# A change to a kernel

A Trainium2 kernel in Tile for eight cores. Each change is traced through the code before it is run; then its result is given, and at the end why.

## The inputs

From the reference program:

~~~python
kernel_name = 'mk_adaln_ffn_d2_seqx_r8_2c241c'
~~~

The reference program's inputs, by name, type and shape, before any split over the cores:

~~~text
x: bfloat16 [32, 128, 128]
cond_1024: bfloat16 [32, 128]
L0_ffn_W_gate: bfloat16 [128, 8]
L0_ffn_W1: bfloat16 [8, 128, 512]
L0_ffn_b1: bfloat16 [8, 512]
L0_ffn_W2: bfloat16 [8, 512, 128]
L0_ffn_b2: bfloat16 [8, 128]
L1_cond_w_W: bfloat16 [256, 256]
L1_cond_w_b: bfloat16 [256]
L1_cond_wx_W: bfloat16 [128, 128]
L1_cond_wx_b: bfloat16 [128]
L1_cond_wh_W: bfloat16 [128, 128]
L1_cond_wh_b: bfloat16 [128]
L1_ffn_router_w: bfloat16 [8, 128]
L1_ffn_w_fc: bfloat16 [8, 512, 128]
L1_ffn_w_proj: bfloat16 [8, 128, 512]
L1_ffn_shared_fc: bfloat16 [512, 128]
L1_ffn_shared_proj: bfloat16 [128, 512]
~~~

## The kernel

This version passes the check below.

~~~python
import bisect
import concourse.bass as bass
from concourse import mybir
AF = mybir.ActivationFunctionType
ALU = mybir.AluOpType
AX = mybir.AxisListType
f32 = mybir.dt.float32
bf16 = mybir.dt.bfloat16
f16 = mybir.dt.float16
ET = mybir.EngineType
S = 128
NB = 4
E8 = 8
L0T = [8, 8, 16, 32, 32, 32]
L1T = [32, 32, 32, 16, 8, 8]
STEP = 1189.0
LAT = 260.0
def input_shard_spec():
    return {
        "x": (("core_a", "core_b", "hbm"), None, None),
        "cond_1024": (("core_a", "core_b", "hbm"), None),
    }
class Op:
    __slots__ = ("eng", "dur", "fn", "deps", "start", "fin")
    def __init__(self, eng, dur, fn, deps=()):
        self.eng, self.dur, self.fn, self.deps = eng, dur, fn, [d for d in deps if d is not None]
        self.start = self.fin = None
class Timeline:
    def __init__(self):
        self.iv = []
    def fit(self, t, dur):
        i = bisect.bisect_left(self.iv, (t, t))
        if i > 0 and self.iv[i - 1][1] > t:
            t = self.iv[i - 1][1]
        while i < len(self.iv) and self.iv[i][0] < t + dur:
            t = max(t, self.iv[i][1])
            i += 1
        return t
    def add(self, a, b):
        bisect.insort(self.iv, (a, b))
class Sched:
    def __init__(self):
        self.tl = {e: Timeline() for e in ("pe", "act", "dve", "pool", "sp")}
        self.ops = []
        self.banks = {}
    def put(self, op, t):
        for d in op.deps:
            t = max(t, d.fin + (LAT if d.eng != op.eng else (130.0 if op.eng not in ("pe", "act") else 0.0)))
        t = self.tl[op.eng].fit(t, op.dur)
        op.start, op.fin = t, t + op.dur
        self.tl[op.eng].add(op.start, op.fin)
        self.ops.append(op)
        return op
    def fixed(self, op, t):
        op.start, op.fin = t, t + op.dur
        self.tl[op.eng].add(op.start, op.fin)
        self.ops.append(op)
        return op
    def late(self, op, t):
        op.start, op.fin = t, t + op.dur
        self.ops.append(op)
        return op
    def reserve(self, eng, a, b):
        self.tl[eng].add(a, b)
    def job(self, names, ops, t):
        best = None
        for nm in names:
            bk = self.banks.setdefault(nm, [])
            t0 = t
            gaps = [(-1e18, bk[0][0])] if bk else [(-1e18, 1e18)]
            for i in range(len(bk)):
                gaps.append((bk[i][1], bk[i + 1][0] if i + 1 < len(bk) else 1e18))
            for g0, g1 in gaps:
                tt = max(t0, g0 + LAT)
                if tt >= g1:
                    continue
                sim = {}
                cur = {}
                ok = True
                for op in ops:
                    s = tt
                    for d in op.deps:
                        f = sim[id(d)] if id(d) in sim else d.fin
                        s = max(s, f + (LAT if d.eng != op.eng else (130.0 if op.eng not in ("pe", "act") else 0.0)))
                    s = max(s, cur.get(op.eng, 0))
                    s = self.tl[op.eng].fit(s, op.dur)
                    sim[id(op)] = s + op.dur
                    cur[op.eng] = s + op.dur
                    if s + op.dur + LAT > g1:
                        ok = False
                        break
                if ok:
                    if best is None or s + op.dur < best[0]:
                        best = (s + op.dur, nm, tt)
                    break
        _, nm, tt = best
        prev = {}
        for op in ops:
            if op.eng in prev:
                op.deps.append(prev[op.eng])
            prev[op.eng] = op
            self.put(op, tt)
        bisect.insort(self.banks[nm], (min(o.start for o in ops), max(o.fin for o in ops)))
        return nm
def kernel(tc, ins, outs):
    nc = tc.nc
    out = outs[0]
    import contextlib
    with contextlib.ExitStack() as st:
        cp = st.enter_context(tc.sbuf_pool(name="c", bufs=1))
        pp = st.enter_context(tc.psum_pool(name="ps", bufs=1))
        def sb(name, shape, dt):
            return cp.tile(shape, dt, name=name)
        pe, act, dve, pool, sp = nc.tensor, nc.scalar, nc.vector, nc.gpsimd, nc.sync
        xo = sb("xo", [128, 4, 128], bf16)
        cb = sb("cb", [128, 4, 128], bf16)
        c4 = sb("c4", [4, 128], bf16)
        Wg = sb("Wg", [128, 8], bf16)
        b1 = sb("b1", [8, 512], bf16)
        b2 = sb("b2", [8, 128], bf16)
        W1 = sb("W1", [128, 8, 512], bf16)
        W2 = sb("W2", [128, 8, 512], bf16)
        Wx = sb("Wx", [128, 256], bf16)
        Wr = sb("Wr", [128, 256], bf16)
        wx = sb("wx", [128, 128], bf16)
        wh = sb("wh", [128, 128], bf16)
        bia = sb("bia", [1, 512], bf16)
        FCn = sb("FCn", [128, 9, 512], bf16)
        PJn = sb("PJn", [128, 9, 512], bf16)
        rw = sb("rw", [8, 128], bf16)
        If = sb("If", [128, 128], f32)
        Ib = sb("Ib", [128, 128], bf16)
        Ih = sb("Ih", [128, 128], f16)
        I8 = sb("I8", [128, 128], bf16)
        onesh = sb("onesh", [128, 512], f16)
        Dm = sb("Dm", [8, 8, 512], f16)
        dum = sb("dum", [128, 2], f32)
        D0a = sb("D0a", [128, 4, 2], f32)
        Zt = sb("Zt", [128, 4], f32)
        Hc = sb("Hc", [128, 4], f32)
        D0b = sb("D0b", [128, 4, 6], f32)
        D1b = sb("D1b", [128, 4, 6], f32)
        def bank(name):
            return pp.tile([128, 512], f32, name=name)
        ph, po, pc = bank("ph"), bank("po"), bank("pc")
        BK = {n: bank(n) for n in ("b0", "b1k", "b2k", "ya", "oa")}
        KW = dict(start=False, stop=True, skip_group_check=True)
        K1 = dict(start=True, stop=True, skip_group_check=True)
        prod = sb("prod", [128, 4, 128], f32)
        lg = sb("lg", [128, 4], f32)
        lga = sb("lga", [128, 8, 4], f32)
        cap = ins["cond_1024"][:, :]
        xT = sb("xT", [128, 128, 4], bf16)
        gx = sb("gx", [128, 4, 8], f32)
        r8 = sb("r8", [128, 4, 8], f32)
        rd = sb("rd", [128, 4, 8], f32)
        rT = sb("rT", [128, 8], bf16)
        nrT = sb("nrT", [128, 8], bf16)
        nWr = sb("nWr", [128, 256], bf16)
        nwh = sb("nwh", [128, 128], bf16)
        HS = sb("HS", [128, 129, 4, 6], f16)
        BIG = sb("BIG", [128, 4], f32)
        nH0 = sb("nH0", [128, 4], f32)
        sc = 1.0 / float(128.0 ** 0.5)
        ENG = {ET.PE, ET.Activation, ET.DVE, ET.Pool, ET.SP}
        st.enter_context(tc.manual_schedule(engines=ENG))
        if True:
            sp.dma_start(out=xo[:], in_=ins["x"][:, :, :].rearrange("b t d -> t b d"))
            act.dma_start(out=cb[:], in_=bass.AP(cap.tensor, cap.offset, [[0, 128], [128, 4], [1, 128]]))
            act.dma_start(out=Wg[:], in_=ins["L0_ffn_W_gate"][:, :])
            act.dma_start(out=c4[:], in_=cap)
            dve.memset(dum[:], 0.0)
            act.activation(dum[:, 0:1], dum[:, 1:2], AF.Exp)
            def ldW1(h):
                es = slice(4 * h, 4 * h + 4)
                sp.dma_start(out=W1[:, es, :], in_=ins["L0_ffn_W1"][es, :, :].rearrange("e d h -> d e h"))
            sp.dma_start(out=Wr[:], in_=ins["L1_cond_w_W"][128:256, :])
            ldW1(0)
            sp.dma_start(out=b1[:], in_=ins["L0_ffn_b1"][:, :])
            sp.dma_start(out=b2[:], in_=ins["L0_ffn_b2"][:, :])
            pool.memset(If[:], 0.0)
            pool.affine_select(out=If[:], in_=If[:], compare_op=ALU.not_equal, fill=1.0, base=0,
                               pattern=[[-1, 128]], channel_multiplier=1)
            dve.memset(onesh[:], 1.0)
            dve.memset(D0a[:], 0.0)
            dve.memset(D0b[:], 0.0)
            dve.memset(D1b[:], 0.0)
            dve.memset(D0b[:, :, 2], -1.0)
            dve.memset(D0b[:, :, 3], 1.0)
            dve.tensor_copy(Ib[:], If[:])
            pool.tensor_copy(Ih[:], If[:])
            pool.dma_start(out=bia[:, 0:256], in_=ins["L1_cond_w_b"][:].unsqueeze(0))
            pool.dma_start(out=bia[:, 256:384], in_=ins["L1_cond_wx_b"][:].unsqueeze(0))
            pool.dma_start(out=bia[:, 384:512], in_=ins["L1_cond_wh_b"][:].unsqueeze(0))
            dve.tensor_scalar(I8[:], If[:], 8.0, None, ALU.mult)
            for b in range(4):
                dve.scalar_tensor_tensor(prod[:, b, :], xo[:, b, :], sc, cb[:, b, :], ALU.mult, ALU.mult, accum_out=lg[:, b:b + 1])
            for b in range(4):
                pe.matmul(BK["b0"][:, 128 * b:128 * b + 128], xo[:, b, :], Ib[:], start=(b == 0), stop=True, skip_group_check=True)
            act.copy(xT[:].rearrange("p t b -> p b t"), BK["b0"][:].rearrange("p (b t) -> p b t", b=4))
            for b in range(4):
                pe.matmul(BK["b1k"][:, 8 * b:8 * b + 8], xT[:, :, b], Wg[:], start=(b == 0), stop=True, skip_group_check=True)
            pe.matmul(BK["b2k"][:, 128:132], c4[:], Ib[0:4, 0:4], **K1)
            for i in range(3):
                pe.matmul(BK["oa"][:], onesh[:, 0:128], onesh[:], **K1)
            pe.matmul(ph[:], bia[:, 0:128], onesh[0:1, :], **K1)
            pe.matmul(po[:], bia[:, 128:256], onesh[0:1, :], **K1)
            pe.matmul(pc[:, 0::2], bia[:, 384:512], onesh[0:1, 0:256], **K1)
            pe.matmul(pc[:, 1::2], bia[:, 256:384], onesh[0:1, 0:256], **KW)
            for i in range(3):
                pe.matmul(BK["oa"][:], onesh[:, 0:128], onesh[:], **K1)
        with tc.collective(replica_groups=[list(range(8))], shared_outs=[lga[:]], sems=1) as cc:
            (recv,) = cc.sems
            inc = cc.remote_dma_broadcast_einops(lga[:], lg[:], remote_sem=recv, repeat="R p f -> S p R f")
            pool.memset(W1[0:1, 4, 0:1], 0.0)
            pool.memset(W2[0:1, 0, 0:1], 0.0)
            pool.memset(W2[0:1, 4, 0:1], 0.0)
            ldW1(1)
            for h in range(2):
                es = slice(4 * h, 4 * h + 4)
                sp.dma_start(out=W2[:, es, :].rearrange("p e (k d) -> p e k d", k=4),
                             in_=ins["L0_ffn_W2"][es, :, :].rearrange("e (p k) d -> p e k d", k=4))
            sp.dma_start(out=wh[:], in_=ins["L1_cond_wh_W"][:, :])
            sp.dma_start(out=Wx[:], in_=ins["L1_cond_w_W"][0:128, :])
            sp.dma_start(out=wx[:], in_=ins["L1_cond_wx_W"][:, :])
            sp.dma_start(out=rw[:], in_=ins["L1_ffn_router_w"][:, :])
            sp.dma_start(out=FCn[:, 0:8, :].rearrange("p e (k d) -> p e k d", k=4),
                         in_=ins["L1_ffn_w_fc"][:, :, :].rearrange("e (p k) d -> p e k d", k=4))
            sp.dma_start(out=FCn[:, 8, :].rearrange("p (k d) -> p k d", k=4),
                         in_=ins["L1_ffn_shared_fc"][:, :].rearrange("(p k) d -> p k d", k=4))
            sp.dma_start(out=PJn[:, 0:8, :], in_=ins["L1_ffn_w_proj"][:, :, :].rearrange("e d h -> d e h"))
            sp.dma_start(out=PJn[:, 8, :], in_=ins["L1_ffn_shared_proj"][:, :])
            cc.wait_inc(recv, 16, acquire=[lga[:]])
        nmx = sb("nmx", [128, 1], f32)
        ea = sb("ea", [128, 32], f32)
        eo = sb("eo", [128, 4], f32)
        Z = sb("Z", [128, 1], f32)
        rZ = sb("rZ", [128, 1], f32)
        w = sb("w", [128, 4], f32)
        g = sb("g", [128, 4, 8], f32)
        gd = sb("gd", [128, 4, 8], f32)
        ge = sb("ge", [128, 4, 8], f32)
        gu = sb("gu", [128, 4, 8], f32)
        gs = sb("gs", [128, 4], f32)
        gr = sb("gr", [128, 4], f32)
        gw = sb("gw", [128, 4, 8], f32)
        rd2 = sb("rd2", [128, 4, 8], f32)
        m = sb("m", [128, 4, 8], f16)
        wm = sb("wm", [128, 4, 8], f16)
        mT = sb("mT", [8, 128, 4], f16)
        if True:
            dve.tensor_copy(gx[:], BK["b1k"][:, 0:32].rearrange("p (b e) -> p b e", e=8))
            for b in range(4):
                dve.max(r8[:, b, :], gx[:, b, :])
            dve.tensor_tensor(rd[:], gx[:], r8[:, :, 0:1].to_broadcast([128, 4, 8]), ALU.subtract)
            dve.tensor_tensor(rd2[:], gx[:], r8[:, :, 1:2].to_broadcast([128, 4, 8]), ALU.subtract)
            dve.tensor_reduce(nmx[:], lga[:].rearrange("p r b -> p (r b)"), AX.X, ALU.max, negate=True)
            dve.tensor_copy(Hc[:], BK["b2k"][:, 128:132])
            dve.tensor_scalar(nH0[:], Hc[:], -1.0, None, ALU.mult)
            dve.tensor_copy(HS[:, 0, :, 3], Hc[:])
            dve.tensor_tensor(BIG[:], nH0[:], Hc[:], ALU.max)
            dve.tensor_tensor(HS[:, 0, :, 5], HS[:, 0, :, 3], Hc[:], ALU.subtract)
            dve.tensor_scalar(D1b[:, :, 2], BIG[:], 1.0, 49152.0, ALU.max, ALU.mult)
            dve.tensor_scalar(D1b[:, :, 3], D1b[:, :, 2], -1.0, None, ALU.mult)
            act.activation(eo[:], lg[:], AF.Exp, bias=nmx[:])
            act.activation(ea[:], lga[:].rearrange("p r b -> p (r b)"), AF.Exp, bias=nmx[:], accum_out=Z[:])
            dve.tensor_tensor(gd[:], rd[:], eo[:].unsqueeze(2).to_broadcast([128, 4, 8]), ALU.mult)
            dve.reciprocal(rZ[:], Z[:])
            dve.tensor_scalar(w[:], eo[:], rZ[:], None, ALU.mult)
            act.activation(ge[:], gd[:], AF.Exp, scale=rZ[:])
            act.activation(dum[:, 0:1], dum[:, 1:2], AF.Sigmoid)
            for b in range(4):
                dve.scalar_tensor_tensor(gu[:, b, :], rd2[:, b, :], 0.0, ge[:, b, :], ALU.is_ge, ALU.mult, accum_out=gs[:, b:b + 1])
            dve.reciprocal(gr[:], gs[:])
            dve.tensor_tensor(gw[:], gu[:], w[:].unsqueeze(2).to_broadcast([128, 4, 8]), ALU.mult)
            dve.tensor_tensor(m[:], gu[:], gr[:].unsqueeze(2).to_broadcast([128, 4, 8]), ALU.mult)
            dve.tensor_tensor(wm[:], gw[:], gr[:].unsqueeze(2).to_broadcast([128, 4, 8]), ALU.mult)
            T0 = L0T[0]
            for b in range(4):
                pe.matmul(BK["ya"][0:8, T0 * b:T0 * b + T0], m[:, b, :], Ih[:, 0:T0], start=(b == 0), stop=True, skip_group_check=True)
            act.copy(mT[:, 0:T0, :].rearrange("p t b -> p b t"), BK["ya"][0:8, 0:4 * T0].rearrange("p (b t) -> p b t", b=4))
            def fD0():
                dve.tensor_tensor(Dm[:, :, 0:4 * T0], mT[:, 0:T0, :].rearrange("p t b -> p (t b)").unsqueeze(1).to_broadcast([8, 8, 4 * T0]),
                                  If[0:8, 0:8].unsqueeze(2).to_broadcast([8, 8, 4 * T0]), ALU.mult)
            act.mul(nWr[:], Wr[:], -1.0)
            act.mul(nwh[:], wh[:], -1.0)
        sc_ = Sched()
        x1h = sb("x1h", [128, 128, 4], bf16)
        x1l = sb("x1l", [128, 128, 4], bf16)
        GEN = ["b0", "b1k", "b2k"]
        NM0, NM1 = 4 * max(L0T), 4 * max(L1T)
        SET0 = [(sb(f"MV_{i}", [128, 8 * NM0], f16), sb(f"H0_{i}", [128, 32 * NM0], f16)) for i in range(2)]
        SET1 = [(sb(f"HB_{i}", [128, NM1], f16), sb(f"H2_{i}", [128, 36 * NM1], bf16), sb(f"YM_{i}", [128, 8, 128], bf16)) for i in range(2)]
        def mmd(ncol):
            return max(28.0, 2.0 + 0.84 * ncol)
        def l0_chunk(t0, T, tmin, prev=None, par=0):
            if prev is not None:
                tmin = max(tmin, prev.fin + LAT)
            n = 4 * T
            ne = min(4, 512 // n)
            G = min(32, 512 // n)
            tok = slice(t0, t0 + T)
            MV = SET0[par][0][:, 0:8 * n].rearrange("p (e n) -> p e n", n=n)
            H = SET0[par][1][:, 0:32 * n].rearrange("p (i n) -> p i n", n=n)
            vt = xT[:, tok, :].rearrange("p t b -> p (t b)")
            evM = {}
            dmo = []
            qn = min(n, 32)
            for q0 in range(4 * t0, 4 * t0 + n if t0 else 0, qn):
                def fD(q0=q0):
                    pool.tensor_tensor(Dm[:, :, q0:q0 + qn], mT[:].rearrange("p t b -> p (t b)")[:, q0:q0 + qn].unsqueeze(1).to_broadcast([8, 8, qn]),
                                       If[0:8, 0:8].unsqueeze(2).to_broadcast([8, 8, qn]), ALU.mult)
                dmo.append(sc_.put(Op("pool", 580.0, fD, [mto[t0]]), tmin))
            for e0 in range(0, 8, ne):
                if t0 == 0 and e0:
                    dmo.append(sc_.put(Op("dve", 335.0, fD0, [evM[0]]), tmin))
                hold = {}
                ops = []
                for e in range(e0, e0 + ne):
                    def fA(e=e, e0=e0, hold=hold):
                        seg = BK[hold["b"]][:, (e - e0) * n:(e - e0 + 1) * n].rearrange("p (t b) -> p t b", b=4)
                        for b in range(4):
                            pe.matmul(seg[:, :, b], wm[:, b, e:e + 1].to_broadcast([128, 128]), Ih[:, tok], start=(e == e0 and b == 0), stop=True, skip_group_check=True)
                    ops.append(Op("pe", 4 * mmd(T), fA))
                npe = len(ops)
                step_e = min(ne, max(1, 256 // n))
                for e in range(e0, e0 + ne, step_e):
                    def fB(e=e, e0=e0, hold=hold, step_e=step_e):
                        dve.tensor_tensor(MV[:, e:e + step_e, :], BK[hold["b"]][:, (e - e0) * n:(e - e0 + step_e) * n].rearrange("p (e n) -> p e n", n=n),
                                          vt.unsqueeze(1).to_broadcast([128, step_e, n]), ALU.mult)
                    o = Op("dve", 70 + 1.04 * step_e * n, fB, [ops[npe - 1]])
                    ops.append(o)
                    for j in range(step_e):
                        evM[e + j] = o
                hold["b"] = sc_.job(GEN, ops, tmin)
            ev = {}
            gE = G // 4
            for i0 in range(0, 32, G):
                hold = {}
                e0 = i0 // 4
                def fA(e0=e0, hold=hold):
                    bk = BK[hold["b"]]
                    for k in range(4):
                        for e in range(gE):
                            j = k * gE + e
                            pe.matmul(bk[:, j * n:(j + 1) * n], W1[:, e0 + e, k::4], MV[:, e0 + e, :], start=(t0 == 0 and j == 0), stop=True, skip_group_check=True)
                def fA2(e0=e0, hold=hold):
                    bk = BK[hold["b"]]
                    for k in range(4):
                        pe.matmul(bk[:, k * gE * n:(k + 1) * gE * n].rearrange("p (e n) -> p e n", n=n), b1[:, k::4], Dm[:, e0:e0 + gE, 4 * t0:4 * t0 + n], start=(t0 > 0 and k == 0), stop=True, skip_group_check=True)
                Hf = H[:, i0:i0 + G, :].rearrange("p i n -> p (i n)")
                def fB(Hf=Hf, hold=hold):
                    act.activation(Hf[:, 0:256], BK[hold["b"]][:, 0:256], AF.Relu)
                def fB2(Hf=Hf, hold=hold):
                    act.activation(Hf[:, 256:512], BK[hold["b"]][:, 256:512], AF.Relu)
                a = Op("pe", max(440.0, G * mmd(n)), fA, [evM[e0 + e] for e in range(gE)])
                a2 = Op("pe", 440.0, fA2, dmo)
                aa = [a2, a] if t0 else [a, a2]
                aa[1].deps.append(aa[0])
                b = Op("act", 275.0, fB, [aa[1]])
                b_ = Op("act", 275.0, fB2, [aa[1]])
                hold["b"] = sc_.job(GEN, aa + [b, b_], tmin)
                for i in range(i0, i0 + G):
                    ev[i] = b_
            ops = []
            def fI():
                y = BK["ya"]
                pe.matmul(y[:, 0:n], b2[:], mT[:, tok, :].rearrange("p t b -> p (t b)"), **K1)
                for b in range(4):
                    pe.matmul(y[:, 0:n].rearrange("p (t b) -> p t b", b=4)[:, :, b], xo[:, b, :], I8[:, tok], **KW)
            ops.append(Op("pe", mmd(n) + 4 * mmd(T), fI))
            for i0 in range(0, 32, min(G, 8)):
                def fY(i0=i0):
                    for i in range(i0, i0 + min(G, 8)):
                        j = i % G
                        k, e = j // gE, i // G * gE + j % gE
                        pe.matmul(BK["ya"][:, 0:n], W2[:, e, 128 * k:128 * k + 128], H[:, i, :], **KW)
                ops.append(Op("pe", min(G, 8) * mmd(n), fY, [ev[i0], ops[0]]))
            def fh():
                act.mul(x1h[:, tok, :].rearrange("p t b -> p (t b)"), BK["ya"][:, 0:n], 0.125)
            def fl():
                dve.scalar_tensor_tensor(x1l[:, tok, :].rearrange("p t b -> p (t b)"), BK["ya"][:, 0:n], 0.125,
                                         x1h[:, tok, :].rearrange("p t b -> p (t b)"), ALU.mult, ALU.subtract)
            oh = Op("act", 60 + 0.84 * n, fh, ops[1:])
            ol = Op("dve", 70 + 1.05 * n, fl, [oh])
            ops += [oh, ol]
            sc_.job(["ya"], ops, tmin)
            xh = x1h[:, tok, :].rearrange("p t b -> p (t b)")
            xl = x1l[:, tok, :].rearrange("p t b -> p (t b)")
            last = None
            a0 = t0
            while a0 < t0 + T:
                a1 = min(t0 + T, (a0 // 64 + 1) * 64)
                r0, k = a0 % 64, a1 - a0
                nn = 4 * k
                G0 = ph[:, 4 * a0:4 * a0 + nn]
                G1 = po[:, 4 * a0:4 * a0 + nn]
                C = pc[:, 8 * r0:8 * r0 + 2 * nn]
                xh = x1h[:, a0:a1, :].rearrange("p t b -> p (t b)")
                xl = x1l[:, a0:a1, :].rearrange("p t b -> p (t b)")
                deps = [oh]
                if a0 >= 64:
                    def fz(r0=r0, nn=nn, C=C):
                        dve.memset(C, 0.0)
                    z_ = sc_.put(Op("dve", 65 + 1.05 * nn, fz, [hdone[a1 - 65]]), hdone[a1 - 65].fin + LAT)
                    deps.append(z_)
                W3 = ((G0, 0, Wx[:, 0:128]), (G1, 128, Wx[:, 128:256]), (C[:, 1::2], 256, wx[:]))
                def fP(a0=a0, nn=nn, W3=W3, C=C, xh=xh):
                    one = onesh[0:1, 0:nn]
                    for d, w0, w in W3:
                        if a0 >= 64 and w0 == 256:
                            pe.matmul(d, bia[:, w0:w0 + 128], one, **KW)
                        pe.matmul(d, w, xh, **KW)
                    if a0 >= 64:
                        pe.matmul(C[:, 0::2], bia[:, 384:512], one, **KW)
                def fP2(W3=W3, xl=xl):
                    for d, w0, w in W3:
                        pe.matmul(d, w, xl, **KW)
                p1 = sc_.put(Op("pe", (5 if a0 >= 64 else 3) * mmd(nn), fP, deps), tmin)
                p_ = sc_.put(Op("pe", 3 * mmd(nn), fP2, [p1, ol]), tmin)
                if last is None or p_.fin > last.fin:
                    last = p_
                a0 = a1
            return last
        dm1 = sb("dm1", [1, 1], f32)
        def step(t, B):
            hi, nlo = HS[:, t, :, 3], HS[:, t, :, 5]
            r = t % 64
            hid = ph[:, 4 * t:4 * t + 4]
            og = po[:, 4 * t:4 * t + 4]
            cx = pc[:, 8 * r:8 * r + 8]
            cxv = cx.rearrange("p (b two) -> p b two", two=2)
            c = cxv[:, :, 0]
            def f_pe():
                pe.matmul(og, Wr[:, 128:256], hi, **KW)
                pe.matmul(og, nWr[:, 128:256], nlo, **KW)
                pe.matmul(hid, Wr[:, 0:128], hi, **KW)
                pe.matmul(hid, nWr[:, 0:128], nlo, **KW)
                pe.matmul(c, wh[:], hi, **KW)
                pe.matmul(c, nwh[:], nlo, **KW)
            sc_.late(Op("pe", 180.0, f_pe), B)
            sc_.reserve("pe", B - 10, B + 185)
            def f_sig():
                act.activation(Zt[:], og, AF.Sigmoid, scale=-1.0)
                act.activation(D0a[:, :, 1], hid, AF.Sigmoid)
            sc_.late(Op("act", 110.0, f_sig), B + 227)
            def f_th():
                act.activation(D1b[:].rearrange("p b s -> p s b")[:, 0::4, :], cxv[:, :, 1].unsqueeze(1).to_broadcast([128, 2, 4]), AF.Tanh)
            sc_.late(Op("act", 58.0, f_th), B + 709)
            sc_.reserve("act", B + 210, B + 350)
            sc_.reserve("act", B + 690, B + 770)
            def f_z():
                dve.tensor_scalar(D0b[:].rearrange("p b s -> p s b")[:, 1::4, :], Zt[:].unsqueeze(1).to_broadcast([128, 2, 4]), 1e-30, -1.0, ALU.max, ALU.mult)
                dve.tensor_tensor_scan(cx, D0a[:].rearrange("p a b -> p (a b)"), cx, 0.0, ALU.mult, ALU.add)
                dve.scalar_tensor_tensor(D1b[:].rearrange("p b s -> p s b")[:, 1::4, :], Zt[:].unsqueeze(1).to_broadcast([128, 2, 4]), 1.0, Hc[:].unsqueeze(1).to_broadcast([128, 2, 4]), ALU.subtract, ALU.mult)
                dve.reciprocal(D0b[:, :, 4], D0b[:, :, 1])
                dve.tensor_copy(dm1[0:1, 0:1], D0b[0:1, 3, 4:5])
            sc_.late(Op("dve", 310.0, f_z), B + 433)
            def f_u():
                dve.tensor_tensor_scan(HS[:, t + 1, :, :].rearrange("p b s -> p (b s)"), D0b[:].rearrange("p b s -> p (b s)"),
                                       D1b[:].rearrange("p b s -> p (b s)"), 0.0, ALU.mult, ALU.add)
            sc_.late(Op("dve", 100.0, f_u), B + 940)
            sc_.reserve("dve", B + 420, B + 1045)
            def f_h():
                pool.tensor_tensor(Hc[:], HS[:, t + 1, :, 3], HS[:, t + 1, :, 5], ALU.subtract)
            sc_.reserve("pool", B + 1180, B + 1360)
            sc_.late(Op("pool", 150.0, f_h), B + 1195)
        def hfin(t, B):
            o = Op("dve", 100.0, None)
            o.start, o.fin = B + 940, B + 1040
            return o
        def fmT():
            for b in range(4):
                pe.matmul(BK["oa"][0:8, 128 * b:128 * b + 128], m[:, b, :], Ih[:], start=(b == 0), stop=True, skip_group_check=True)
        mtp = Op("pe", 440.0, fmT)
        mto = {}
        jm = [mtp]
        for i in range(1, len(L0T)):
            ts = slice(sum(L0T[:i]), sum(L0T[:i + 1]))
            def fmTe(ts=ts):
                act.copy(mT[:, ts, :].rearrange("p t b -> p b t"), BK["oa"][0:8, :].rearrange("p (b t) -> p b t", b=4)[:, :, ts])
            mto[ts.start] = Op("act", 60 + 3.4 * L0T[i], fmTe, [mtp])
            jm.append(mto[ts.start])
        Tn = [(sum(L0T[:i]), L0T[i]) for i in range(len(L0T))]
        cur = 0.0
        rdy = l0_chunk(Tn[0][0], Tn[0][1], 0.0)
        sc_.job(["oa"], jm, rdy.fin)
        l0f = [rdy]
        hdone = {}
        for i, (t0, T) in enumerate(Tn):
            start = max(cur, rdy.fin + 200)
            for s in range(T):
                step(t0 + s, start + s * STEP)
                hdone[t0 + s] = hfin(t0 + s, start + s * STEP)
            cur = start + T * STEP
            if i + 1 < len(Tn):
                l0f.append(l0_chunk(Tn[i + 1][0], Tn[i + 1][1], max(0.0, l0f[0].fin - 300.0), l0f[i - 1] if i >= 1 else None, (i + 1) % 2))
                rdy = l0f[-1]
                print("chunk", i, start, "next ready", rdy.fin, "end", cur)
        FCT = sb("FCT", [128, 9, 512], bf16)
        PJT = sb("PJT", [128, 9, 512], bf16)
        tr = {}
        for nm, src, dst in (("f", FCn, FCT), ("p", PJn, PJT)):
            for e in (8, 0, 1, 2, 3, 4, 5, 6, 7):
                hold = {}
                def fA(nm=nm, src=src, e=e, hold=hold):
                    bk = BK[hold["b"]]
                    for k in range(4):
                        i_ = src[:, e, 128 * k:128 * k + 128] if nm == "f" else src[:, e, k::4]
                        pe.matmul(bk[:, 128 * k:128 * k + 128], i_, Ib[:], start=(k == 0), stop=True, skip_group_check=True)
                ops = [Op("pe", 450.0, fA)]
                for h in range(2):
                    def fB(dst=dst, e=e, hold=hold, h=h):
                        act.copy(dst[:, e, 256 * h:256 * h + 256], BK[hold["b"]][:, 256 * h:256 * h + 256])
                    ops.append(Op("act", 275.0, fB, [ops[0]]))
                hold["b"] = sc_.job(GEN, ops, 10000.0)
                tr[(nm, e)] = ops[-1]
        NC1 = len(L1T)
        hold_r = {}
        def fRa():
            pe.matmul(BK[hold_r["b"]][:, 0:8], rw[:], Ib[0:8, 0:8], **K1)
        def fRb():
            act.copy(rT[:], BK[hold_r["b"]][:, 0:8])
            act.mul(nrT[:], BK[hold_r["b"]][:, 0:8], -1.0)
        ra = Op("pe", 30.0, fRa)
        rb = Op("act", 120.0, fRb, [ra])
        hold_r["b"] = sc_.job(GEN, [ra, rb], 8000.0)
        OUT = [sb(f"OUT{i}", [128, 128], bf16) for i in range(NC1)]
        EV = [sb(f"EV{i}", [128, 8, 128], bf16) for i in range(NC1)]
        ov = out[:, :, :].rearrange("(r b) t d -> r t b d", b=4)
        def l1_chunk(ci, t0, T, prev, cc):
            n = 4 * T
            G = min(36, 512 // n)
            hd = hdone[t0 + T - 1]
            tmin = hd.fin
            if prev is not None:
                tmin = max(tmin, prev.fin + LAT)
            tk = slice(t0 + 1, t0 + T + 1)
            lt = sb(f"lt{ci}", [n, 8], f32)
            l8 = sb(f"l8{ci}", [n, 8], f32)
            nb = sb(f"nb{ci}", [n, 1], f32)
            sg = sb(f"sg{ci}", [n, 8], f32)
            mm_ = sb(f"mm{ci}", [n, 8], f32)
            par = ci % 2
            HB = SET1[par][0][:, 0:n]
            YM = SET1[par][2][0:n]
            H2 = SET1[par][1][:, 0:36 * n].rearrange("p (i n) -> p i n", n=n)
            hold = {}
            def fA(hold=hold):
                bk = BK[hold["b"]]
                pe.matmul(bk[0:n, 0:8], HS[:, tk, :, 3], rT[:], **K1)
                pe.matmul(bk[0:n, 0:8], HS[:, tk, :, 5], nrT[:], **KW)
            a = Op("pe", 120.0, fA, [hd])
            def fB(hold=hold):
                dve.tensor_copy(lt[:], BK[hold["b"]][0:n, 0:8])
                dve.max(l8[:], lt[:])
                dve.scalar_tensor_tensor(nb[:], l8[:, 0:1], -1.0, l8[:, 1:2], ALU.mult, ALU.subtract)
            b = Op("dve", 450.0, fB, [a])
            hold["b"] = sc_.job(GEN, [a, b], tmin)
            def fpk():
                dve.tensor_tensor(HB.rearrange("p (t b) -> p t b", b=4), HS[:, tk, :, 3], HS[:, tk, :, 5], ALU.subtract)
            o0 = sc_.put(Op("dve", 70 + 1.05 * n, fpk, [hd]), tmin)
            def fC():
                act.activation(sg[:], lt[:], AF.Sigmoid, bias=nb[:], scale=2.0)
            c = sc_.put(Op("act", 100.0, fC, [b]), tmin)
            def fD():
                dve.scalar_tensor_tensor(mm_[:], lt[:], l8[:, 1:2], sg[:], ALU.is_ge, ALU.mult)
            d = sc_.put(Op("dve", 80.0, fD, [c]), tmin)
            tiles = [(8, k) for k in range(4)] + [(e, k) for e in range(8) for k in range(4)]
            ev = {}
            for i0 in range(0, 36, G):
                grp = tiles[i0:i0 + G]
                hold = {}
                ng = len(grp) * n
                def fA(grp=grp, hold=hold):
                    bk = BK[hold["b"]]
                    for j, (e, k) in enumerate(grp):
                        pe.matmul(bk[:, j * n:(j + 1) * n], FCT[:, e, 128 * k:128 * k + 128], HB, start=(j == 0), stop=True, skip_group_check=True)
                a = Op("pe", min(840.0, len(grp) * mmd(n)), fA, [o0] + [tr[("f", e)] for e, k in grp])
                def fC(i0=i0, grp=grp):
                    h = H2[:, i0:i0 + len(grp), :].rearrange("p e n -> p (e n)")
                    dve.tensor_tensor(h, h, h, ALU.mult)
                jb = [a]
                for c0 in range(0, ng, 256):
                    c1 = min(ng, c0 + 256)
                    def fB(i0=i0, c0=c0, c1=c1, grp=grp, hold=hold):
                        act.activation(H2[:, i0:i0 + len(grp), :].rearrange("p e n -> p (e n)")[:, c0:c1], BK[hold["b"]][:, c0:c1], AF.Relu)
                    jb.append(Op("act", 62 + 0.83 * (c1 - c0), fB, [a]))
                b = jb[-1]
                hold["b"] = sc_.job(GEN, jb, tmin)
                c = sc_.put(Op("dve", 55 + 0.53 * ng, fC, [b]), tmin)
                for j in range(len(grp)):
                    ev[i0 + j] = c
            def fI():
                o = BK["oa"]
                pe.matmul(o[0:n, 0:128], x1h[:, t0:t0 + T, :].rearrange("p t b -> p (t b)"), Ib[:], **K1)
                pe.matmul(o[0:n, 0:128], x1l[:, t0:t0 + T, :].rearrange("p t b -> p (t b)"), Ib[:], **KW)
            def fS():
                for i in range(4):
                    pe.matmul(BK["oa"][0:n, 0:128], H2[:, i, :], PJT[:, 8, 128 * i:128 * i + 128], **KW)
            ops = [Op("pe", 2 * mmd(128), fI)]
            ops.append(Op("pe", 4 * mmd(128), fS, [ops[0], ev[3], tr[("p", 8)]]))
            if n > 32:
                for e0 in range(0, 8, 4):
                    hold = {}
                    jb = []
                    for e in range(e0, e0 + 4):
                        def fO(e=e, e0=e0, hold=hold):
                            for k in range(4):
                                pe.matmul(BK[hold["b"]][0:n, 128 * (e - e0):128 * (e - e0) + 128], H2[:, 4 + 4 * e + k, :], PJT[:, e, 128 * k:128 * k + 128],
                                          start=(e == e0 and k == 0), stop=True, skip_group_check=True)
                        jb.append(Op("pe", 4 * mmd(128), fO, [ev[4 + 4 * e + k] for k in range(4)] + [tr[("p", e)]]))
                    for e in range(e0, e0 + 4, 2):
                        def fY(e=e, e0=e0, hold=hold):
                            dve.tensor_tensor(YM[:, e:e + 2, :], BK[hold["b"]][0:n, 128 * (e - e0):128 * (e - e0) + 256].rearrange("p (e d) -> p e d", d=128),
                                              mm_[:, e:e + 2].unsqueeze(2).to_broadcast([n, 2, 128]), ALU.mult)
                        jb.append(Op("dve", 330.0, fY, [jb[3], d]))
                    hold["b"] = sc_.job(GEN, jb, tmin)
                    for e in range(e0, e0 + 4, 2):
                        def fQ(e=e):
                            for j in (e, e + 1):
                                pe.matmul(BK["oa"][0:n, 0:128], Ib[0:n, 0:n], YM[:, j, :], **KW)
                        ops.append(Op("pe", 2 * mmd(128), fQ, [ops[0], jb[4 + (e - e0) // 2]]))
            else:
                mh = sb(f"mh{ci}", [n, 8], f16)
                MS = sb(f"MS{ci}", [128, 8 * n], f32)
                YT = sb(f"YT{ci}", [128, 8, n], bf16)
                def fE():
                    dve.tensor_copy(mh[:], mm_[:])
                e_ = sc_.put(Op("dve", 70.0, fE, [d]), tmin)
                hold = {}
                def fM(hold=hold):
                    for e in range(8):
                        pe.matmul(BK[hold["b"]][:, e * n:(e + 1) * n], mh[:, e:e + 1].to_broadcast([n, 128]), Ih[0:n, 0:n],
                                  start=(e == 0), stop=True, skip_group_check=True)
                def fMe(hold=hold):
                    act.copy(MS[:], BK[hold["b"]][:, 0:8 * n])
                ma = Op("pe", 8 * mmd(n), fM, [e_])
                mb = Op("act", 62 + 0.83 * 8 * n, fMe, [ma])
                hold["b"] = sc_.job(GEN, [ma, mb], tmin)
                hold = {}
                jb = []
                for e in range(8):
                    def fO(e=e, hold=hold):
                        for k in range(4):
                            pe.matmul(BK[hold["b"]][:, n * e:n * e + n], PJT[:, e, 128 * k:128 * k + 128], H2[:, 4 + 4 * e + k, :],
                                      start=(e == 0 and k == 0), stop=True, skip_group_check=True)
                    jb.append(Op("pe", 4 * mmd(n), fO, [ev[4 + 4 * e + k] for k in range(4)] + [tr[("p", e)]]))
                for e0 in range(0, 8, 4):
                    def fY(e0=e0, hold=hold):
                        dve.tensor_tensor(YT[:, e0:e0 + 4, :].rearrange("p e n -> p (e n)"), BK[hold["b"]][:, n * e0:n * e0 + 4 * n], MS[:, n * e0:n * e0 + 4 * n], ALU.mult)
                    jb.append(Op("dve", 200.0, fY, [jb[7], mb]))
                hold["b"] = sc_.job(GEN, jb, tmin)
                for e0 in range(0, 8, 4):
                    def fQ(e0=e0):
                        for j in range(e0, e0 + 4):
                            pe.matmul(BK["oa"][0:n, 0:128], YT[:, j, :], Ib[:], **KW)
                    ops.append(Op("pe", 4 * mmd(128), fQ, [ops[0], jb[8 + e0 // 4]]))
            def fZ():
                act.copy(OUT[ci][0:n, :], BK["oa"][0:n, 0:128])
            ops.append(Op("act", 170.0, fZ, ops[1:]))
            sc_.job(["oa"], ops, tmin)
            def fG():
                inc = cc.remote_dma_broadcast_einops(EV[ci][0:n], OUT[ci][0:n], remote_sem=cc.sems[ci], repeat="R p f -> S p R f")
                cc.wait_inc(cc.sems[ci], inc, acquire=[EV[ci][0:n]])
                for b in range(4):
                    q = (sp, act)[b % 2] if ci == NC1 - 1 else sp
                    q.dma_start(out=ov[:, t0:t0 + T, b, :].rearrange("r t d -> t r d"), in_=EV[ci][b:n:4])
            sc_.put(Op("pool", 400.0, fG, [ops[-1]]), tmin)
            return ops[-1]
        Tm = [(sum(L1T[:i]), L1T[i]) for i in range(len(L1T))]
        with tc.collective(replica_groups=[list(range(8))], shared_outs=[e[:] for e in EV], sems=NC1) as cc:
            fins = []
            for ci, (t0, T) in enumerate(Tm):
                fins.append(l1_chunk(ci, t0, T, fins[ci - 2] if ci >= 2 else None, cc))
                print("L1", ci, "h ready", hdone[t0 + T - 1].fin, "done", fins[-1].fin)
            order = sorted(range(len(sc_.ops)), key=lambda i: (sc_.ops[i].start, i))
            for i in order:
                sc_.ops[i].fn()
~~~

## The check

Each version is built for the chip and then run in the instruction-level simulator with its race detector on. The run must end, and the outputs must be finite and agree with the reference within bounds. A version can fail by a data race, a semaphore race, a deadlock, NaN or inf, wrong values, a read of memory that it has not written, or a refusal by the build. The simulator fills memory that was never written with NaN and refuses most reads of bytes that still belong to an earlier tile. Tile gives a tile its slot at its first write; tiles of one tag take their slots in the order in which the code first writes them, while other ready work may be reordered; a deadlock over slots is found when the kernel is built. The race detector takes semaphore waits and drains, with what follows from them, as order. Queue order serves between TensorE's matmuls and transposes, except in the row-tile case below; on another engine it does not order a compute instruction's write after an earlier compute instruction's read, whatever the distance. It also counts as data races, when nothing orders them, two engines on one PSUM bank and 32-partition quadrant, reads included; two matmuls from different row tiles of one tiling mode into one bank and quadrant; and two Pool instructions in which different Q7 cores both read or both write the same 16 partitions, the cores being counted from each operand's start partition. A wait on an engine's compute instruction covers its earlier compute instructions. Most reads of SBUF or PSUM bytes last written under another tensor's name are refused, padding included.

## Change 1, to the kernel above

~~~diff
--- before.py
+++ after.py
@@ -168,7 +168,6 @@
             sp.dma_start(out=xo[:], in_=ins["x"][:, :, :].rearrange("b t d -> t b d"))
             act.dma_start(out=cb[:], in_=bass.AP(cap.tensor, cap.offset, [[0, 128], [128, 4], [1, 128]]))
             act.dma_start(out=Wg[:], in_=ins["L0_ffn_W_gate"][:, :])
-            act.dma_start(out=c4[:], in_=cap)
             dve.memset(dum[:], 0.0)
             act.activation(dum[:, 0:1], dum[:, 1:2], AF.Exp)
             def ldW1(h):
@@ -178,6 +177,7 @@
             ldW1(0)
             sp.dma_start(out=b1[:], in_=ins["L0_ffn_b1"][:, :])
             sp.dma_start(out=b2[:], in_=ins["L0_ffn_b2"][:, :])
+            sp.dma_start(out=c4[:], in_=cap)
             pool.memset(If[:], 0.0)
             pool.affine_select(out=If[:], in_=If[:], compare_op=ALU.not_equal, fill=1.0, base=0,
                                pattern=[[-1, 128]], channel_multiplier=1)
@@ -189,28 +189,30 @@
             dve.memset(D0b[:, :, 3], 1.0)
             dve.tensor_copy(Ib[:], If[:])
             pool.tensor_copy(Ih[:], If[:])
-            pool.dma_start(out=bia[:, 0:256], in_=ins["L1_cond_w_b"][:].unsqueeze(0))
-            pool.dma_start(out=bia[:, 256:384], in_=ins["L1_cond_wx_b"][:].unsqueeze(0))
-            pool.dma_start(out=bia[:, 384:512], in_=ins["L1_cond_wh_b"][:].unsqueeze(0))
             dve.tensor_scalar(I8[:], If[:], 8.0, None, ALU.mult)
             for b in range(4):
                 dve.scalar_tensor_tensor(prod[:, b, :], xo[:, b, :], sc, cb[:, b, :], ALU.mult, ALU.mult, accum_out=lg[:, b:b + 1])
             for b in range(4):
                 pe.matmul(BK["b0"][:, 128 * b:128 * b + 128], xo[:, b, :], Ib[:], start=(b == 0), stop=True, skip_group_check=True)
             act.copy(xT[:].rearrange("p t b -> p b t"), BK["b0"][:].rearrange("p (b t) -> p b t", b=4))
+            for i in range(2):
+                pe.matmul(BK["oa"][:], onesh[:, 0:128], onesh[:], **K1)
             for b in range(4):
                 pe.matmul(BK["b1k"][:, 8 * b:8 * b + 8], xT[:, :, b], Wg[:], start=(b == 0), stop=True, skip_group_check=True)
-            pe.matmul(BK["b2k"][:, 128:132], c4[:], Ib[0:4, 0:4], **K1)
-            for i in range(3):
+        with tc.collective(replica_groups=[list(range(8))], shared_outs=[lga[:]], sems=1) as cc:
+            (recv,) = cc.sems
+            pool.dma_start(out=bia[:, 0:256], in_=ins["L1_cond_w_b"][:].unsqueeze(0))
+            pool.dma_start(out=bia[:, 256:384], in_=ins["L1_cond_wx_b"][:].unsqueeze(0))
+            pool.dma_start(out=bia[:, 384:512], in_=ins["L1_cond_wh_b"][:].unsqueeze(0))
+            for i in range(2):
                 pe.matmul(BK["oa"][:], onesh[:, 0:128], onesh[:], **K1)
             pe.matmul(ph[:], bia[:, 0:128], onesh[0:1, :], **K1)
             pe.matmul(po[:], bia[:, 128:256], onesh[0:1, :], **K1)
             pe.matmul(pc[:, 0::2], bia[:, 384:512], onesh[0:1, 0:256], **K1)
             pe.matmul(pc[:, 1::2], bia[:, 256:384], onesh[0:1, 0:256], **KW)
+            pe.matmul(BK["b2k"][:, 128:132], c4[:], Ib[0:4, 0:4], **K1)
             for i in range(3):
                 pe.matmul(BK["oa"][:], onesh[:, 0:128], onesh[:], **K1)
-        with tc.collective(replica_groups=[list(range(8))], shared_outs=[lga[:]], sems=1) as cc:
-            (recv,) = cc.sems
             inc = cc.remote_dma_broadcast_einops(lga[:], lg[:], remote_sem=recv, repeat="R p f -> S p R f")
             pool.memset(W1[0:1, 4, 0:1], 0.0)
             pool.memset(W2[0:1, 0, 0:1], 0.0)
@@ -252,9 +254,9 @@
             dve.tensor_copy(gx[:], BK["b1k"][:, 0:32].rearrange("p (b e) -> p b e", e=8))
             for b in range(4):
                 dve.max(r8[:, b, :], gx[:, b, :])
+            dve.tensor_reduce(nmx[:], lga[:].rearrange("p r b -> p (r b)"), AX.X, ALU.max, negate=True)
             dve.tensor_tensor(rd[:], gx[:], r8[:, :, 0:1].to_broadcast([128, 4, 8]), ALU.subtract)
             dve.tensor_tensor(rd2[:], gx[:], r8[:, :, 1:2].to_broadcast([128, 4, 8]), ALU.subtract)
-            dve.tensor_reduce(nmx[:], lga[:].rearrange("p r b -> p (r b)"), AX.X, ALU.max, negate=True)
             dve.tensor_copy(Hc[:], BK["b2k"][:, 128:132])
             dve.tensor_scalar(nH0[:], Hc[:], -1.0, None, ALU.mult)
             dve.tensor_copy(HS[:, 0, :, 3], Hc[:])
@@ -278,7 +280,7 @@
             T0 = L0T[0]
             for b in range(4):
                 pe.matmul(BK["ya"][0:8, T0 * b:T0 * b + T0], m[:, b, :], Ih[:, 0:T0], start=(b == 0), stop=True, skip_group_check=True)
-            act.copy(mT[:, 0:T0, :].rearrange("p t b -> p b t"), BK["ya"][0:8, 0:4 * T0].rearrange("p (b t) -> p b t", b=4))
+            dve.tensor_copy(mT[:, 0:T0, :].rearrange("p t b -> p b t"), BK["ya"][0:8, 0:4 * T0].rearrange("p (b t) -> p b t", b=4))
             def fD0():
                 dve.tensor_tensor(Dm[:, :, 0:4 * T0], mT[:, 0:T0, :].rearrange("p t b -> p (t b)").unsqueeze(1).to_broadcast([8, 8, 4 * T0]),
                                   If[0:8, 0:8].unsqueeze(2).to_broadcast([8, 8, 4 * T0]), ALU.mult)
@@ -469,12 +471,13 @@
             o = Op("dve", 100.0, None)
             o.start, o.fin = B + 940, B + 1040
             return o
-        def fmT():
-            for b in range(4):
+        jm = []
+        for b in range(4):
+            def fmT(b=b):
                 pe.matmul(BK["oa"][0:8, 128 * b:128 * b + 128], m[:, b, :], Ih[:], start=(b == 0), stop=True, skip_group_check=True)
-        mtp = Op("pe", 440.0, fmT)
+            mtp = Op("pe", 120.0, fmT)
+            jm.append(mtp)
         mto = {}
-        jm = [mtp]
         for i in range(1, len(L0T)):
             ts = slice(sum(L0T[:i]), sum(L0T[:i + 1]))
             def fmTe(ts=ts):
@@ -484,7 +487,7 @@
         Tn = [(sum(L0T[:i]), L0T[i]) for i in range(len(L0T))]
         cur = 0.0
         rdy = l0_chunk(Tn[0][0], Tn[0][1], 0.0)
-        sc_.job(["oa"], jm, rdy.fin)
+        sc_.job(["oa"], jm, rdy.fin + 500.0)
         l0f = [rdy]
         hdone = {}
         for i, (t0, T) in enumerate(Tn):
~~~

### Trace

1. Hunks in order.
 - Hunks 1 and 2: the `c4` load leaves the ACT queue and joins the SP queue after `b2`.
 - Hunk 3: the three `bia` loads on Pool, the `ph`/`po`/`pc` bias matmuls, the `c4` matmul into `b2k` and five `oa` warm-ups move inside the first collective, before the broadcast. Two `oa` warm-ups now stand before the `b1k` matmuls, so there are seven instead of six.
 - Hunk 4: the `nmx` reduce moves ahead of `rd`/`rd2`.
 - Hunk 5: the first `mT` evacuation goes from ACT to DVE.
 - Hunk 6: one `mtp` op of four matmuls becomes four ops of 120.
 - Hunk 7: the `jm` job starts at `rdy.fin + 500.0`.

2. `c4`. Its only reader is `pe.matmul(BK["b2k"][:, 128:132], c4[:], Ib[0:4, 0:4], **K1)`, which is written after the new load, under the same tile name. Tile supplies the DMA wait. SP is an HWDGE queue and the load is plain, so it is legal there. `Hc` copies `b2k[:, 128:132]` after the collective block, so the write precedes the read in the text. Nothing else touches `b2k` in between.

3. Pool loads inside the collective. They write `bia` columns 0:256, 256:384 and 384:512, on partition 0. The matmul readers follow in the text and use 0:128, 128:256, 384:512 and 256:384, so every column is written first. Could PE waiting on `bia` block the broadcast? The broadcast reads `lg`, which DVE makes from `xo` and `cb`; neither needs PE or `bia`. Pool issues the three loads and moves on. PE waits only for Pool's DMAs and SP's `c4`. There is no cycle. Placing ordinary loads inside the block is not new in kind either: SP loads and Pool memsets stood there, and the last collective carries PE, ACT and DVE work.

4. PSUM flags. `pc[:, 0::2]` keeps K1 and `pc[:, 1::2]` keeps KW, in that order. The first clears the bank's bits and sets the even columns; the second overwrites odd columns whose bits are clear. `ph` and `po` are each whole-bank K1. The warm-ups write `oa` from `onesh`, set by DVE earlier. Until `fmT` only PE touches `oa`, so no second engine shares the bank. `b1k` still begins with `start=(b == 0)`.

5. The `nmx` move. `dve.tensor_reduce(nmx[:], lga...)` is still after `cc.wait_inc(recv, 16, acquire=[lga[:]])`. `rd` and `rd2` do not touch `lga` or `nmx`. `eo` and `ea` on ACT come later. This closes.

6. The DVE evacuation. `ya` partitions 0:8, columns 0:32, fp32 in PSUM, go to f16 `mT` in SBUF: one PSUM input and an SBUF write, so the write-dtype rule for PSUM does not apply. Shapes are [8, 4, 8] on both sides. `fD0` on DVE reads `mT[:, 0:8]` afterwards; this is a same-engine read after a write, and the Trainium skill's VectorE page warns that the drain alone does not protect it. Tile tracks the read-after-write and generates the wait. Chunk 0's `fI` on PE overwrites `ya` with K1 after the DVE read in issue order; Tile orders that too.

7. Splitting `fmT`. `def fmT(b=b)` binds b, and `mtp` after the loop is the b=3 op, on which each `fmTe` depends. `job` chains the four PE ops, so b=0, with its start flag, goes first. Other PE ops may fall in between, but `sc_.banks["oa"]` keeps the bank for this job. Columns 128b are disjoint, so b=1..3 overwrite where bits are clear. Good values result.

8. The later `jm` start is the dangerous part. Emission follows `start`, and an op with no declared dependency can be emitted before its producer. `fI` reads `mT[:, tok, :]`, yet `Op("pe", mmd(n) + 4 * mmd(T), fI)` lists no deps on `mto`. Is chunk 1's `fI` (tokens 8:16) now emitted before `fmTe` writes `mT[:, 8:16]`?

9. Times with R = chunk 0's `rdy.fin`. T=8, n=32, so a gen op is 4*28 = 112 and `fI` is about 28.9 + 112 = 141. New `jm`: PE R+500..R+980; `mto[8]` starts about R+1240 and ends about R+1327. Step 0 has B = R+200, reserving PE R+190..R+385; step 1 reserves R+1379..R+1574.

10. Chunk 1 has tmin = R-300. With `oh.fin` = X, `p1` is X+260..X+347, `ol` X+260..X+364, and `p_` X+624..X+710 = R. So PE is free R-300..R-87. The eight gen ops are placed before `fI`: one at R-300..R-188 (a second would end past R-87), one at R..R+112, one at R+385..R+497, one at R+980..R+1092; the second job gives R+1092..R+1204, ..R+1316, then R+1574..R+1686 and ..R+1798.

11. `fI` cannot start before `ya` is free: ol.fin + 260 = R-87, and PE is busy until R. Remaining holes are R+112..R+190 (78), R+497..R+500 (3) and R+1316..R+1379 (63), all under 141. So `fI` lands about R+1798, after `mto[8]` at R+1240. Should a gen op be held later by a bank or a DVE wait, could a hole of 141 open early? R..R+190 is the only risky one: it needs the R..R+112 gen op absent. That op has no deps beyond its chain and its bank was already taken at R-300. If its whole job began later because all GEN banks were held, the hole would open. Chunk 0's GEN evacuations precede its last `ya` matmuls, `oh`, `ol` and `p_`, more than 700 before R, so the banks are free. The order holds.

12. Chunk 2's `fI` needs `ya` after chunk 1's whole job. Chunk 1's H groups depend on `dmo`: `mto[8]` end + 260 + 580, about R+2170, so chunk 1's `ya` ends well past R+3000. The five `mto` copies last 87+114+169*3, ending about R+1950. Later chunks are later still. Dm builds carry `[mto[t0]]` explicitly.

13. Other undeclared reads: `wm`, `xT`, `xo`, `b2` are all written before the scheduler's ops. `MV`/`H` reuse is gated by `prev`; `x1h` in the L1 `fI` is long written by the time of `hd`. The `oa` bank is booked by `jm`, before any L1 tmin. New act copies overlapping the step reservations change only estimated times.

14. Weighing: no fault found. The riskiest access is chunk 1's `fI` reading `mT[:, 8:16]`; it is closed by the PE holes left by `sc_.reserve("pe", B - 10, B + 185)` and the gen ops, which put it after `mto[8]`. That closing rests on computed times, so some doubt stays. The forecast is a pass.

Verdict before the run: it passes the check (chance of passing: 83 in 100).

### Result

The version passed the check.

## Why change 1 passed

A near version read memory that it had not written, or went out of bounds:

~~~text
concourse.bass_interp.WorkerFailure: Worker process crashed during simulation: 1 (exit code 1), 2 (exit code 1), 3 (exit code 1), 4 (exit code 1), 5 (exit code 1), 6 (exit code 1), 7 (exit code 1), 8 (exit code 1)
Worker 1 raised RuntimeError: Attempt to read data for sbuf tensor bia_112 (id: 18) accessed memory that's uninitialized
(The other workers' errors are in this exception's `raised`, and on stderr.)
~~~

From that version to this one:

~~~diff
--- before.py
+++ after.py
@@ -200,4 +200,9 @@
             for b in range(4):
                 pe.matmul(BK["b1k"][:, 8 * b:8 * b + 8], xT[:, :, b], Wg[:], start=(b == 0), stop=True, skip_group_check=True)
+        with tc.collective(replica_groups=[list(range(8))], shared_outs=[lga[:]], sems=1) as cc:
+            (recv,) = cc.sems
+            pool.dma_start(out=bia[:, 0:256], in_=ins["L1_cond_w_b"][:].unsqueeze(0))
+            pool.dma_start(out=bia[:, 256:384], in_=ins["L1_cond_wx_b"][:].unsqueeze(0))
+            pool.dma_start(out=bia[:, 384:512], in_=ins["L1_cond_wh_b"][:].unsqueeze(0))
             for i in range(2):
                 pe.matmul(BK["oa"][:], onesh[:, 0:128], onesh[:], **K1)
@@ -209,9 +214,4 @@
             for i in range(3):
                 pe.matmul(BK["oa"][:], onesh[:, 0:128], onesh[:], **K1)
-        with tc.collective(replica_groups=[list(range(8))], shared_outs=[lga[:]], sems=1) as cc:
-            (recv,) = cc.sems
-            pool.dma_start(out=bia[:, 0:256], in_=ins["L1_cond_w_b"][:].unsqueeze(0))
-            pool.dma_start(out=bia[:, 256:384], in_=ins["L1_cond_wx_b"][:].unsqueeze(0))
-            pool.dma_start(out=bia[:, 384:512], in_=ins["L1_cond_wh_b"][:].unsqueeze(0))
             inc = cc.remote_dma_broadcast_einops(lga[:], lg[:], remote_sem=recv, repeat="R p f -> S p R f")
             pool.memset(W1[0:1, 4, 0:1], 0.0)
~~~

The bias loads are the easiest place to break. In this version `pool.dma_start(out=bia[:, 0:256], ...)` and its two companions are the first work after `(recv,) = cc.sems`, and only then come `pe.matmul(ph[:], bia[:, 0:128], ...)`, the `po` matmul and the two `pc` matmuls. The loads cover 0:256, 256:384 and 384:512, hence all 512 columns that the four matmuls read. With writes ahead of reads in the text, Tile's tracked dependency makes PE wait for the DMAs.

The near version had the same loads below those matmuls, next to the broadcast. Its message, `sbuf tensor bia_112` ... `uninitialized`, names `bia`; the reader was likely the `ph` matmul, the first to use it. The rule comes from the check and the message: most reads of SBUF or PSUM, a plain matmul's operands included, need an earlier write of those bytes. Tile draws no dependency from a read to a load written later.

Opening the collective earlier adds no cycle: the broadcast reads `lg`, which needs neither `bia` nor PE. `cc.wait_inc` holds no engine; it gates later uses of `lga`, and the moved `nmx` reduce still follows it.

The relocated `c4` load still precedes its `b2k` matmul. The split `fmT` keeps its start flag on b = 0, and `job` chains the four ops.

The trace in hindsight. The forecast was right. One remark is false: step 11 calls R..R+190 the only risky hole, yet if the second gen job were held later, R+1092..R+1379 (287) would also admit `fI` before `mto[8]` at R+1240. The free GEN banks that the step names close this hole too, so its conclusion stands. Step 3 decided it: it matched the three load ranges with the four reads and their order, the point at which the near version failed. Step 14 nevertheless ranked `mT[:, 8:16]` as the riskiest access. Recounted, that holds: `fI` lasts about 141, the holes left are 78, 3 and 63, and it starts about R+1798, after `mto[8]` at R+1240. The pass settles the doubt there about computed times for this build in the simulator. Steps 2, 3 and 6 leaned on Tile's generated waits for `c4`, `bia` and `mT`; the pass agrees. No chip run is shown.

To carry over. When loads and their readers are moved around a block boundary, list each column range read and check that a load of it, under that name, stands earlier in the code.
